# A change to a kernel

A Trainium2 kernel in raw Bass. Each change is traced through the code before it is run; then its result is given, and at the end why.

## The inputs

From the reference program:

~~~python
kernel_name = 'mk_adaln_ffn_d1_seqx_r2_032373'
_drawn_inputs = setup_inputs
def setup_inputs(seed: int=0):
    np.random.seed(seed)
    _w = jnp.asarray
    def _rec_inputs():
        import jax
        import jax.numpy as jnp
        _rk = jax.random.key(seed)
        x = -0.000125 + 0.9999 * jax.random.normal(jax.random.fold_in(_rk, 1), (2, 2048, 512), jnp.float32)
        _lenS = 2048 - jax.random.randint(jax.random.fold_in(_rk, 7), (2,), 0, max(1, 2048 // 4) + 1, jnp.int32)
        _lenS2 = 2048 - jax.random.randint(jax.random.fold_in(_rk, 8), (2,), 0, max(1, 2048 // 4) + 1, jnp.int32)
        cond_1024 = jax.random.uniform(jax.random.fold_in(_rk, 11), (2, 512), jnp.float32, 0.0, 0.999927)
        return (x, cond_1024)
    x, cond_1024 = _rec_inputs()
    def _L0_cond_setup():
        import jax, jax.numpy as jnp
        import numpy as np
        DT = 0.001
        key = jax.random.key(seed)
        k1, k2 = jax.random.split(key)
        inputs = jax.random.normal(k1, (16, 1024, 512), dtype=jnp.float32)
        initial_state = jax.random.uniform(k2, (16, 512), dtype=jnp.float32)
        return {'inputs': inputs, 'initial_state': initial_state}
    _L0_cond_all = _L0_cond_setup()
    _L0_cond_in = {k: v for k, v in _L0_cond_all.items() if k in ()}
    del _L0_cond_all
    def _L0_ffn_setup():
        import jax, jax.numpy as jnp
        import numpy as np
        B, S, D = (4, 1024, 512)
        N_EXPERTS, EXPERT_SIZE = (16, 128)
        WIDTH = N_EXPERTS * EXPERT_SIZE
        key = jax.random.key(seed)
        k_x, k_w1, k_w2, k_g = jax.random.split(key, 4)
        x = jax.random.normal(k_x, (B, S, D), dtype=jnp.float32)
        w1 = jax.random.normal(k_w1, (D, WIDTH), dtype=jnp.float32) / np.sqrt(D).astype(np.float32)
        b1 = jnp.zeros((WIDTH,), dtype=jnp.float32)
        w2 = jax.random.normal(k_w2, (WIDTH, D), dtype=jnp.float32) / np.sqrt(WIDTH).astype(np.float32)
        b2 = jnp.zeros((D,), dtype=jnp.float32)
        return {'x': x, 'w1': w1, 'b1': b1, 'w2': w2, 'b2': b2}
    _L0_ffn_all = _L0_ffn_setup()
    _L0_ffn_in = {k: v for k, v in _L0_ffn_all.items() if k in ('w1', 'b1', 'w2', 'b2')}
    del _L0_ffn_all
    return {'x': x, 'cond_1024': cond_1024, 'L0_ffn_w1': _L0_ffn_in['w1'], 'L0_ffn_b1': _L0_ffn_in['b1'], 'L0_ffn_w2': _L0_ffn_in['w2'], 'L0_ffn_b2': _L0_ffn_in['b2']}
def setup_inputs(seed=0):
    import zlib
    import numpy as np
    out = dict(_drawn_inputs(seed))
    spreads = {'L0_ffn_b1': (0.0, 0.8), 'L0_ffn_b2': (0.0, 0.8)}
    factors = {}
    for name, (base, spread) in spreads.items():
        noise = np.random.default_rng([zlib.crc32(name.encode()), seed]).standard_normal(out[name].shape)
        drawn = base * np.exp(spread * noise) if base else spread * noise
        out[name] = jnp.asarray(drawn.astype(out[name].dtype))
    for name, factor in factors.items():
        out[name] = (out[name] * factor).astype(out[name].dtype)
    return out
~~~

## The kernel

This version passes the check below.

~~~python
from contextlib import ExitStack
import numpy as np
import concourse.bass as bass
from concourse import mybir
ALU = mybir.AluOpType
ACT = mybir.ActivationFunctionType
AX = mybir.AxisListType
F32 = mybir.dt.float32
BF16 = mybir.dt.bfloat16
I32 = mybir.dt.int32
P = 128
DT = 0.001
PER_DT = float(np.float32(1.0 / float(np.float32(DT))))
def spike_ffn(nc, x, cond, w1, b1, w2, b2, spikes_dram, out):
    B, S, D = x.shape
    F = w1.shape[1]
    BLK = S // P
    DC = D // P
    FC = F // P
    SUP = P // BLK
    NT = B * S // P
    ROWS = B * S
    XQ = 4
    TQ = BLK // XQ
    assert BLK == 16 and SUP == 8 and D == 512
    x_blk = x.rearrange("b (p t) d -> b p t d", t=BLK)
    out_blk = out.rearrange("b (p t) d -> b p t d", t=BLK)
    spk_blk = spikes_dram.rearrange("(b p t) d -> b p t d", b=B, t=BLK)
    x_rows = x.rearrange("b s d -> (b s) d")
    out_rows = out.rearrange("b s d -> (b s) d")
    with ExitStack() as ctx:
        def sb(name, shape, dt=F32):
            return ctx.enter_context(nc.sbuf_tensor(name, shape, dt))
        def sem(name):
            return ctx.enter_context(nc.semaphore(name))
        def psum(name):
            return ctx.enter_context(nc.psum_tensor(name, [P, 512], F32))
        x_keep = sb("x_keep", [P, BLK, D])
        acc = [sb(f"acc{b}", [P, BLK, D]) for b in range(B)]
        w1_sb = sb("w1_sb", [P, DC, F])
        w2_sb = sb("w2_sb", [P, FC, D])
        b1_rows = sb("b1_rows", [FC, P])
        b1_col = sb("b1_col", [P, FC])
        relu_b1 = sb("relu_b1", [P, FC])
        b2_all = sb("b2_all", [P, D])
        idle_row = sb("idle_row", [P, D])
        init_all = sb("init_all", [P, B, D])
        ident = sb("ident", [P, P])
        upper = sb("upper", [P, P])
        ones = sb("ones", [P, P])
        block_keep = sb("block_keep", [P, DC * P], BF16)
        group_keep = sb("group_keep", [P, DC * SUP], BF16)
        level1 = sb("level1", [P, DC * P])
        level2 = sb("level2", [P, DC * SUP])
        level2_before = sb("level2_before", [P, DC, SUP + 1])
        block_sum = sb("block_sum", [P, DC, P + 1])
        first_prev = sb("first_prev", [P, D])
        spike_sum = sb("spike_sum", [P, B, BLK])
        active = sb("active", [P, BLK])
        active_run = sb("active_run", [P, BLK])
        rank_f = sb("rank_f", [P, BLK])
        rank_i = sb("rank_i", [P, BLK], I32)
        rank_tile = sb("rank_tile", [P, BLK], I32)
        rank_slot = sb("rank_slot", [P, BLK], I32)
        slot_b = sb("slot_b", [P, BLK], BF16)
        tile_b = sb("tile_b", [P, BLK], BF16)
        active_b = sb("active_b", [P, BLK], BF16)
        iota_i = sb("iota_i", [P, P], I32)
        iota_b = sb("iota_b", [P, P], BF16)
        part_i = sb("part_i", [P, 1], I32)
        part_f = sb("part_f", [P, 1])
        slot_hot = sb("slot_hot", [P, BLK, P], BF16)
        tile_hot = sb("tile_hot", [P, BLK, 3, NT], BF16)
        found = [sb(f"found{b}", [P, 3, NT]) for b in range(B)]
        row_id = sb("row_id", [P, NT])
        missing = sb("missing", [P, NT])
        gather_at = [sb(f"gather_at{b}", [P, NT + 1], I32) for b in range(B)]
        scatter_at = [sb(f"scatter_at{b}", [P, NT], I32) for b in range(B)]
        listed = [sb(f"listed{b}", [P, 1]) for b in range(B)]
        tiles_f = sb("tiles_f", [P, 1])
        tiles_i = [sb(f"tiles_i{b}", [P, 1], I32) for b in range(B)]
        gather_col = [sb(f"gather_col{i}", [P, 1], I32) for i in range(2)]
        scatter_col = sb("scatter_col", [P, 1], I32)
        rows = sb("rows", [P, 4, D])
        spk_rows = [rows[:, i, :] for i in range(2)]
        x_got = [rows[:, 2 + i, :] for i in range(2)]
        spk_t = sb("spk_t", [P, DC, P])
        hidden = sb("hidden", [P, FC, P])
        nearest = [[rows[:, :, :].bitcast(I32),
                    hidden[:, :, :].rearrange("p (t c) k -> p t (c k)", t=4).bitcast(I32)],
                   [acc[0][:, q * TQ:(q + 1) * TQ, :] for q in range(XQ)]]
        near_start = level1[0:1, :].bitcast(I32)
        junk = slot_hot[:, 0:D // P, :]
        ffn = sb("ffn", [P, D])
        ps_turn = psum("ps_turn")
        ps_before = psum("ps_before")
        ps_small = psum("ps_small")
        ps_idle = psum("ps_idle")
        ps_hidden = [psum("ps_hidden0"), psum("ps_hidden1")]
        ps_spk = psum("ps_spk")
        ps_out = psum("ps_out")
        x_in = [[sem(f"x_in{b}_{q}") for q in range(XQ)] for b in range(B)]
        init_in = sem("init_in")
        w1_in = sem("w1_in")
        w2_in = sem("w2_in")
        b1_in = sem("b1_in")
        b2_in = sem("b2_in")
        const_ready = sem("const_ready")
        pool_step = sem("pool_step")
        rates_ready = sem("rates_ready")
        sums_ready = [sem(f"sums_ready{b}") for b in range(B)]
        totals_turned = sem("totals_turned")
        before_ready = sem("before_ready")
        before_turned = sem("before_turned")
        b1_turned = sem("b1_turned")
        b1_ready = sem("b1_ready")
        idle_summed = sem("idle_summed")
        idle_ready = sem("idle_ready")
        idle_added = sem("idle_added")
        idle_stored = [sem(f"idle_stored{b}") for b in range(B)]
        x_again = sem("x_again")
        dve_step = sem("dve_step")
        floors_ready = [sem(f"floors_ready{b}") for b in range(B)]
        sum_ready = sem("sum_ready")
        nearest_ready = sem("nearest_ready")
        pool_spikes = sem("pool_spikes")
        size_summed = sem("size_summed")
        edge_in = [sem(f"edge_in{b}") for b in range(B)]
        spikes_ready = [sem(f"spikes_ready{b}") for b in range(B)]
        spikes_stored = [sem(f"spikes_stored{b}") for b in range(B)]
        row_counts = sem("row_counts")
        row_offsets = sem("row_offsets")
        hots_ready = sem("hots_ready")
        found_ready = sem("found_ready")
        list_ready = sem("list_ready")
        spk_got = [sem(f"spk_got{i}") for i in range(2)]
        xrow_got = [sem(f"xrow_got{i}") for i in range(2)]
        spk_turned = sem("spk_turned")
        spk_copied = sem("spk_copied")
        hidden_summed = sem("hidden_summed")
        hidden_ready = sem("hidden_ready")
        out_summed = sem("out_summed")
        ffn_ready = sem("ffn_ready")
        col_copied = sem("col_copied")
        row_added = sem("row_added")
        ffn_used = sem("ffn_used")
        scattered = sem("scattered")
        block = ctx.enter_context(nc.Block())
        @block.sync
        def _(sp):
            def piece(q):
                return slice(q * TQ, (q + 1) * TQ)
            for q in range(XQ):
                sp.dma_start(x_keep[:, piece(q), :], x_blk[0, :, piece(q), :]).then_inc(x_in[0][q], 16)
            sp.dma_start(b1_rows[:, :], b1.rearrange("(c p) -> c p", p=P)).then_inc(b1_in, 16)
            sp.dma_start(init_all[:, :, :], cond.rearrange("(o b) d -> o b d", o=1).to_broadcast([P, B, D])).then_inc(init_in, 16)
            for q in range(XQ):
                sp.dma_start(acc[1][:, piece(q), :], x_blk[1, :, piece(q), :]).then_inc(x_in[1][q], 16)
            sp.dma_start(w2_sb[:, :, :], w2.rearrange("(c p) d -> p c d", p=P)).then_inc(w2_in, 16)
            sp.dma_start(b2_all[:, :], b2.rearrange("(o d) -> o d", o=1).to_broadcast([P, D])).then_inc(b2_in, 16)
            sp.dma_start(w1_sb[:, :, :], w1.rearrange("(c p) f -> p c f", p=P)).then_inc(w1_in, 16)
            def next_block(b):
                sp.wait_ge(floors_ready[b], 1)
                sp.dma_start(first_prev[1:P, :], acc[b][0:P - 1, BLK - 1, :]).then_inc(edge_in[b], 16)
            next_block(0)
            for q in range(XQ - 1, -1, -1):
                if q > 0:
                    sp.wait_ge(pool_spikes, XQ - q)
                else:
                    sp.wait_ge(spikes_ready[0], 1)
                sp.dma_start(spk_blk[0, :, piece(q), :], acc[0][:, piece(q), :]).then_inc(spikes_stored[0], 16)
            next_block(1)
            for q in range(XQ):
                sp.wait_ge(idle_added, q + 1)
                sp.dma_start(out_blk[0, :, piece(q), :], x_keep[:, piece(q), :]).then_inc(idle_stored[0], 16)
            for q in range(XQ - 1, -1, -1):
                sp.wait_ge(spikes_ready[1], XQ - q)
                sp.dma_start(spk_blk[1, :, piece(q), :], acc[0][:, piece(q), :]).then_inc(spikes_stored[1], 16)
            sp.wait_ge(idle_stored[0], 16 * XQ)
            sp.dma_start(x_keep[:, :, :], x_blk[1]).then_inc(x_again, 16)
            for q in range(XQ):
                sp.wait_ge(idle_added, XQ + q + 1)
                sp.dma_start(out_blk[1, :, piece(q), :], x_keep[:, piece(q), :]).then_inc(idle_stored[1], 16)
            sp.wait_ge(idle_stored[1], 16 * XQ)
        @block.gpsimd
        def _(pool):
            steps = [0]
            def chain(ins):
                steps[0] += 1
                ins.then_inc(pool_step, 1)
                pool.wait_ge(pool_step, steps[0])
            chain(pool.memset(ident[:, :], 0.0))
            chain(pool.memset(ones[:, :], 1.0))
            pool.affine_select(out=ident[:, :], in_=ident[:, :], compare_op=ALU.not_equal, fill=1.0, base=0,
                               pattern=[[-1, P]], channel_multiplier=1).then_inc(const_ready, 1)
            pool.affine_select(out=upper[:, :], in_=ones[:, :], compare_op=ALU.is_gt, fill=0.0, base=0,
                               pattern=[[1, P]], channel_multiplier=-1).then_inc(const_ready, 1)
            pool.iota(iota_i[:, :], pattern=[[1, P]], base=0, channel_multiplier=0).then_inc(const_ready, 1)
            pool.iota(part_i[:, :], pattern=[[1, 1]], base=0, channel_multiplier=1).then_inc(const_ready, 1)
            pool.sem_inc(ffn_used, 1)
            for t in range(1, BLK):
                pool.wait_ge(rates_ready, XQ + t // TQ + 1)
                last = pool.tensor_tensor(acc[1][:, t, :], acc[1][:, t, :], acc[1][:, t - 1, :], ALU.add)
                if t < BLK - 1:
                    chain(last)
            last.then_inc(sums_ready[1], 1)
            for t in range(BLK - 1, TQ - 1, -1):
                pool.wait_ge(floors_ready[0], XQ - (t - 1) // TQ)
                if t == BLK - 1:
                    pool.wait_ge(edge_in[0], 16)
                ins = pool.tensor_tensor(acc[0][:, t, :], acc[0][:, t, :], acc[0][:, t - 1, :], ALU.subtract)
                if t % TQ == 0:
                    ins.then_inc(pool_spikes, 1)
                else:
                    chain(ins)
            pool.wait_ge(list_ready, 1)
            whole = pool.value_load(tiles_i[0][0:1, 0:1], min_val=0, max_val=NT)
            last_row = pool.to_reg(ROWS - 1)
            def gather(b, tile, side):
                pool.tensor_copy(gather_col[side][:, :], gather_at[b][:, bass.ds(tile, 1)]).then_inc(col_copied, 1)
                pool.wait_ge(col_copied, 1)
                pool.sem_clear(col_copied)
                at = bass.IndirectOffsetOnAxis(ap=gather_col[side][:, :], axis=0)
                pool.indirect_dma_start(out=spk_rows[side], out_offset=None,
                                        in_=spikes_dram[0:(b + 1) * S, :], in_offset=at).then_inc(spk_got[side], 16)
                pool.indirect_dma_start(out=x_got[side], out_offset=None,
                                        in_=x_rows, in_offset=at).then_inc(xrow_got[side], 16)
            def finish(b, pair, side, prefetch):
                pool.wait_ge(spk_turned, pair * 2 + side + 1)
                pool.wait_ge(xrow_got[side], pair * 16 + 16)
                pool.tensor_tensor(x_got[side], x_got[side], b2_all[:, :], ALU.add).then_inc(row_added, 1)
                prefetch()
                pool.tensor_copy(scatter_col[:, :], scatter_at[b][:, bass.ds(pair * 2 + side, 1)]).then_inc(row_added, 1)
                pool.wait_ge(row_added, 2)
                pool.wait_ge(ffn_ready, pair * 2 + side + 1)
                pool.tensor_tensor(x_got[side], ffn[:, :], x_got[side], ALU.add).then_inc(row_added, 1)
                pool.wait_ge(row_added, 3)
                pool.sem_clear(row_added)
                pool.sem_inc(ffn_used, 1)
                pool.indirect_dma_start(
                    out=out_rows, out_offset=bass.IndirectOffsetOnAxis(ap=scatter_col[:, :], axis=0),
                    in_=x_got[side], in_offset=None, bounds_check=last_row,
                    oob_is_err=False).then_inc(scattered, 16)
                pool.wait_ge(scattered, pair * 32 + side * 16 + 16)
            pool.wait_ge(spikes_stored[0], 16 * XQ)
            with pool.If(whole > 0):
                gather(0, 0, 0)
            pool.wait_ge(idle_ready, 1)
            pool.wait_ge(b2_in, 16)
            chain(pool.tensor_tensor(idle_row[:, :], idle_row[:, :], b2_all[:, :], ALU.add))
            for t in range(BLK):
                last = pool.tensor_tensor(x_keep[:, t, :], x_keep[:, t, :], idle_row[:, :], ALU.add)
                if t % TQ == TQ - 1:
                    last.then_inc(idle_added, 1)
            pool.wait_ge(idle_stored[0], 16 * XQ)
            with pool.Fori(0, NT // B // 2) as pair:
                for side in range(2):
                    tile = pair * 2 + side
                    def next_tile():
                        with pool.If(tile + 1 < whole):
                            gather(0, tile + 1, 1 - side)
                    with pool.If(tile < whole):
                        finish(0, pair, side, next_tile)
            pool.wait_ge(list_ready, 2)
            tiles = pool.value_load(tiles_i[1][0:1, 0:1], min_val=0, max_val=NT)
            pool.wait_ge(spikes_stored[1], 16 * XQ)
            pool.wait_ge(idle_stored[1], 16 * XQ)
            with pool.Fori(0, NT // 2) as pair:
                for side in range(2):
                    tile = pair * 2 + side
                    def next_tile():
                        with pool.If(tile + 1 < tiles):
                            gather(1, tile + 1, 1 - side)
                    with pool.If(tile >= whole):
                        with pool.If(tile < tiles):
                            with pool.If(tile == whole):
                                gather(1, tile, side)
                            finish(1, pair, side, next_tile)
        @block.scalar
        def _(act):
            for b in range(B):
                src = x_keep if b == 0 else acc[1]
                for q in range(XQ):
                    act.wait_ge(x_in[b][q], 16)
                    act.activation(acc[b][:, q * TQ:(q + 1) * TQ, :], src[:, q * TQ:(q + 1) * TQ, :],
                                   ACT.Relu, scale=DT).then_inc(rates_ready, 1)
                if b == 0:
                    act.wait_ge(b1_turned, 1)
                    act.activation(b1_col[:, :], ps_small[:, 0:FC], ACT.Copy).then_inc(b1_ready, 1)
                    act.wait_ge(b1_ready, 1)
                    act.activation(relu_b1[:, :], b1_col[:, :], ACT.Relu).then_inc(b1_ready, 1)
            for q in range(XQ - 1, -1, -1):
                act.wait_ge(sum_ready, XQ - q)
                if q < 2:
                    act.wait_ge(floors_ready[0], XQ - q - 2)
                act.activation(nearest[0][q % 2], acc[0][:, q * TQ:(q + 1) * TQ, :], ACT.Copy).then_inc(nearest_ready, 1)
            for q in range(XQ - 1, -1, -1):
                if q > 0:
                    act.wait_ge(pool_spikes, XQ - q)
                else:
                    act.wait_ge(spikes_ready[0], 1)
                for t in range((q + 1) * TQ - 1, q * TQ - 1, -1):
                    act.activation(junk, acc[0][:, t, :], ACT.Abs,
                                   accum_out=spike_sum[:, 0, t:t + 1]).then_inc(size_summed, 1)
                    act.wait_ge(size_summed, BLK - t)
                if q == XQ - 1:
                    act.wait_ge(idle_summed, 1)
                    act.activation(idle_row[:, :], ps_idle[:, :], ACT.Copy).then_inc(idle_ready, 1)
            def evacuate(t):
                act.wait_ge(spk_turned, t + 1)
                act.activation(spk_t[:, :, :], ps_spk[:, :], ACT.Copy).then_inc(spk_copied, 1)
                for m in range(FC):
                    act.wait_ge(hidden_summed, t * FC + m + 1)
                    act.activation(hidden[:, m, :], ps_hidden[m % 2][:, 0:P], ACT.Relu,
                                   bias=b1_col[:, m:m + 1], scale=PER_DT).then_inc(hidden_ready, 1)
                act.wait_ge(out_summed, t + 1)
                act.wait_ge(ffn_used, t + 1)
                act.activation(ffn[:, :], ps_out[:, :], ACT.Copy).then_inc(ffn_ready, 1)
            act.wait_ge(list_ready, 1)
            whole = act.value_load(tiles_i[0][0:1, 0:1], min_val=0, max_val=NT)
            with act.Fori(0, NT // B) as t:
                with act.If(t < whole):
                    evacuate(t)
            act.wait_ge(list_ready, 2)
            tiles = act.value_load(tiles_i[1][0:1, 0:1], min_val=0, max_val=NT)
            with act.Fori(0, NT) as t:
                with act.If(t >= whole):
                    with act.If(t < tiles):
                        evacuate(t)
        @block.vector
        def _(dve):
            steps = [0]
            def chain(ins):
                steps[0] += 1
                ins.then_inc(dve_step, 1)
                dve.wait_ge(dve_step, steps[0])
            dve.memset(block_keep[:, :], 1.0)
            chain(dve.memset(group_keep[:, :], 1.0))
            dve.memset(block_keep[:, :].rearrange("p (g k) -> p g k", k=BLK)[:, :, 0:1], 0.0)
            dve.memset(group_keep[:, :].rearrange("p (c g) -> p c g", g=SUP)[:, :, 0:1], 0.0)
            dve.memset(level2_before[:, :, 0:1], 0.0)
            chain(dve.memset(block_sum[:, :, 0:1], 0.0))
            for t in range(1, BLK):
                dve.wait_ge(rates_ready, t // TQ + 1)
                last = dve.tensor_tensor(acc[0][:, t, :], acc[0][:, t, :], acc[0][:, t - 1, :], ALU.add)
                if t < BLK - 1:
                    chain(last)
            last.then_inc(sums_ready[0], 1)
            def block_prefix(b):
                dve.wait_ge(totals_turned, b + 1)
                chain(dve.tensor_tensor_scan(level1[:, :], block_keep[:, :], ps_turn[:, :], 0.0, ALU.mult, ALU.add))
                groups = level1[:, :].rearrange("p (c k) -> p c k", k=BLK)
                chain(dve.tensor_tensor_scan(level2[:, :], group_keep[:, :], groups[:, :, BLK - 1], 0.0,
                                             ALU.mult, ALU.add))
                chain(dve.tensor_copy(level2_before[:, :, 1:SUP + 1], level2[:, :].rearrange("p (c g) -> p c g", g=SUP)))
                if b > 0:
                    dve.wait_ge(before_turned, b)
                dve.tensor_tensor(
                    block_sum[:, :, 1:P + 1].rearrange("p c (g k) -> p c g k", k=BLK),
                    level1[:, :].rearrange("p (c g k) -> p c g k", g=SUP, k=BLK),
                    level2_before[:, :, 0:SUP].rearrange("p c (g o) -> p c g o", o=1).to_broadcast([P, DC, SUP, BLK]),
                    ALU.add).then_inc(before_ready, 1)
            def tokens(b, q):
                return acc[b][:, q * TQ:(q + 1) * TQ, :]
            def four(ap):
                return ap.rearrange("p (o d) -> p o d", o=1).to_broadcast([P, TQ, D])
            def add_before(b, q):
                chain(dve.tensor_tensor(tokens(b, q), tokens(b, q), four(ps_before[:, :]), ALU.add))
                return dve.tensor_tensor(tokens(b, q), tokens(b, q), four(init_all[:, b, :]), ALU.add)
            def floor(b, q, buf):
                chain(dve.tensor_tensor(tokens(b, q), nearest[b][buf], tokens(b, q), ALU.is_gt))
                dve.tensor_tensor(tokens(b, q), nearest[b][buf], tokens(b, q), ALU.subtract).then_inc(floors_ready[b], 1)
            def start_floor(b):
                start = init_all[0:1, b, :]
                chain(dve.tensor_copy(near_start, start))
                chain(dve.tensor_tensor(first_prev[0:1, :], near_start, start, ALU.is_gt))
                chain(dve.tensor_tensor(first_prev[0:1, :], near_start, first_prev[0:1, :], ALU.subtract))
            def list_tokens(b):
                chain(dve.tensor_scalar(active[:, :], spike_sum[:, b, :], 0.0, None, ALU.is_gt))
                dve.tensor_copy(active_b[:, :], active[:, :])
                dve.tensor_tensor_scan(active_run[:, :], ones[:, 0:BLK], active[:, :], 0.0, ALU.mult,
                                       ALU.add).then_inc(row_counts, 1)
                if b == 0:
                    dve.wait_ge(const_ready, 4)
                    dve.tensor_copy(iota_b[:, :], iota_i[:, :])
                    dve.memset(listed[0][:, :], 0.0)
                    chain(dve.tensor_copy(part_f[:, :], part_i[:, :]))
                else:
                    chain(dve.tensor_scalar(part_f[:, :], part_f[:, :], float(P), None, ALU.add))
                dve.wait_ge(row_offsets, b + 1)
                chain(dve.scalar_tensor_tensor(out=rank_f[:, :], in0=active_run[:, :], scalar=ps_small[:, 0:1],
                                               in1=active[:, :], op0=ALU.add, op1=ALU.subtract))
                chain(dve.tensor_scalar(rank_i[:, :], rank_f[:, :], listed[b][:, 0:1], None, ALU.add))
                if b == 0:
                    chain(dve.tensor_copy(listed[1][:, :], ps_small[:, 1:2]))
                else:
                    chain(dve.tensor_scalar(tiles_i[1][:, :], ps_small[:, 1:2], listed[1][:, 0:1], float(P - 1),
                                            ALU.add, ALU.add))
                dve.tensor_scalar(rank_tile[:, :], rank_i[:, :], 7, None, ALU.arith_shift_right)
                chain(dve.tensor_scalar(rank_slot[:, :], rank_i[:, :], P - 1, None, ALU.bitwise_and))
                dve.tensor_copy(tile_b[:, :], rank_tile[:, :])
                chain(dve.tensor_copy(slot_b[:, :], rank_slot[:, :]))
                def over(ap, n):
                    return ap.rearrange("p (t o) -> p t o", o=1).to_broadcast([P, BLK, n])
                def along(ap, n):
                    return ap.rearrange("p (o k) -> p o k", o=1).to_broadcast([P, BLK, n])
                dve.tensor_tensor(slot_hot[:, :, :], over(slot_b[:, :], P), along(iota_b[:, :], P), ALU.is_equal)
                chain(dve.tensor_tensor(tile_hot[:, :, 0, :], over(tile_b[:, :], NT), along(iota_b[:, 0:NT], NT), ALU.is_equal))
                chain(dve.tensor_tensor(tile_hot[:, :, 0, :], tile_hot[:, :, 0, :], over(active_b[:, :], NT), ALU.mult))
                dve.tensor_scalar(tile_hot[:, :, 1, :], tile_hot[:, :, 0, :], part_f[:, 0:1], None, ALU.mult).then_inc(hots_ready, 1)
                dve.tensor_tensor(tile_hot[:, :, 2, :], tile_hot[:, :, 0, :], over(iota_b[:, 0:BLK], NT), ALU.mult).then_inc(hots_ready, 1)
                if b == 0:
                    chain(dve.tensor_copy(tiles_i[0][:, :], listed[1][:, :]))
                chain(dve.tensor_scalar(tiles_i[b][:, :], tiles_i[b][:, :], 7, None, ALU.arith_shift_right))
                dve.wait_ge(found_ready, b + 1)
                in_psum = ps_small[:, 64:64 + 3 * NT].rearrange("p (a k) -> p a k", k=NT)
                if b == 0:
                    chain(dve.tensor_copy(found[0][:, :, :], in_psum))
                else:
                    chain(dve.tensor_tensor(found[1][:, :, :], in_psum, found[0][:, :, :], ALU.add))
                dve.tensor_scalar(missing[:, :], found[b][:, 0, :], -float(ROWS), float(ROWS), ALU.mult, ALU.add)
                chain(dve.scalar_tensor_tensor(out=row_id[:, :], in0=found[b][:, 1, :], scalar=float(BLK),
                                               in1=found[b][:, 2, :], op0=ALU.mult, op1=ALU.add))
                chain(dve.tensor_copy(gather_at[b][:, 0:NT], row_id[:, :]))
                dve.tensor_tensor(scatter_at[b][:, :], missing[:, :], row_id[:, :], ALU.add).then_inc(list_ready, 1)
            block_prefix(0)
            dve.wait_ge(init_in, 16)
            dve.wait_ge(before_turned, 1)
            for q in range(XQ - 1, -1, -1):
                add_before(0, q).then_inc(sum_ready, 1)
                if q < XQ - 1:
                    dve.wait_ge(nearest_ready, XQ - q - 1)
                    floor(0, q + 1, (q + 1) % 2)
            start_floor(0)
            dve.wait_ge(nearest_ready, XQ)
            floor(0, 0, 0)
            dve.wait_ge(floors_ready[0], XQ)
            dve.wait_ge(pool_spikes, XQ - 1)
            for t in range(TQ - 1, 0, -1):
                chain(dve.tensor_tensor(acc[0][:, t, :], acc[0][:, t, :], acc[0][:, t - 1, :], ALU.subtract))
            dve.wait_ge(edge_in[0], 16)
            dve.tensor_tensor(acc[0][:, 0, :], acc[0][:, 0, :], first_prev[:, :], ALU.subtract).then_inc(spikes_ready[0], 1)
            block_prefix(1)
            dve.wait_ge(size_summed, BLK)
            list_tokens(0)
            dve.wait_ge(before_turned, 2)
            dve.wait_ge(spikes_stored[0], 16 * XQ)
            for q in range(XQ - 1, -1, -1):
                chain(add_before(1, q))
                chain(dve.tensor_copy(nearest[1][q].bitcast(I32), tokens(1, q)))
                chain(dve.tensor_tensor(tokens(1, q), nearest[1][q].bitcast(I32), tokens(1, q), ALU.is_gt))
                dve.tensor_tensor(tokens(1, q), nearest[1][q].bitcast(I32), tokens(1, q), ALU.subtract).then_inc(floors_ready[1], 1)
                dve.wait_ge(floors_ready[1], XQ - q)
                if q < XQ - 1:
                    above = slice((q + 1) * TQ, (q + 2) * TQ)
                    below = slice((q + 1) * TQ - 1, (q + 2) * TQ - 1)
                    dve.tensor_tensor(acc[0][:, above, :], acc[1][:, above, :], acc[1][:, below, :],
                                      ALU.subtract).then_inc(spikes_ready[1], 1)
            start_floor(1)
            chain(dve.tensor_tensor(acc[0][:, 1:TQ, :], acc[1][:, 1:TQ, :], acc[1][:, 0:TQ - 1, :], ALU.subtract))
            dve.wait_ge(edge_in[1], 16)
            dve.tensor_tensor(acc[0][:, 0, :], acc[1][:, 0, :], first_prev[:, :], ALU.subtract).then_inc(spikes_ready[1], 1)
            dve.wait_ge(spikes_ready[1], XQ)
            chain(dve.tensor_reduce(spike_sum[:, 1, :], acc[0][:, :, :], AX.X, ALU.max, apply_absolute_value=True))
            list_tokens(1)
            dve.wait_ge(x_again, 16)
            for q in range(XQ):
                piece = x_keep[:, q * TQ:(q + 1) * TQ, :]
                dve.tensor_tensor(piece, piece, four(idle_row[:, :]), ALU.add).then_inc(idle_added, 1)
        @block.tensor
        def _(pe):
            pe.wait_ge(const_ready, 2)
            def turn_totals(b):
                pe.wait_ge(sums_ready[b], 1)
                if b > 0:
                    pe.wait_ge(before_ready, b)
                for c in range(DC):
                    last = pe.transpose(ps_turn[:, c * P:(c + 1) * P], acc[b][:, BLK - 1, c * P:(c + 1) * P], ident[:, :])
                last.then_inc(totals_turned, 1)
            def turn_before(b):
                pe.wait_ge(before_ready, b + 1)
                for c in range(DC):
                    last = pe.transpose(ps_before[:, c * P:(c + 1) * P], block_sum[:, c, 0:P], ident[:, :])
                last.then_inc(before_turned, 1)
            pe.wait_ge(b1_in, 16)
            pe.transpose(ps_small[:, 0:FC], b1_rows[:, :], ident[0:FC, 0:FC]).then_inc(b1_turned, 1)
            turn_totals(0)
            turn_before(0)
            pe.wait_ge(b1_ready, 2)
            pe.wait_ge(w2_in, 16)
            for m in range(FC):
                last = pe.matmul(ps_idle[:, :], relu_b1[:, m:m + 1].to_broadcast([P, P]), w2_sb[:, m, :], start=(m == 0), stop=(m == FC - 1))
            last.then_inc(idle_summed, 1)
            turn_totals(1)
            pe.wait_ge(sum_ready, XQ)
            turn_before(1)
            def list_products(b):
                pe.wait_ge(row_counts, b + 1)
                pe.matmul(ps_small[:, 0:1], upper[:, :], active_run[:, BLK - 1:BLK], start=True, stop=True)
                pe.matmul(ps_small[:, 1:2], ones[:, :], active_run[:, BLK - 1:BLK], start=True, stop=True).then_inc(row_offsets, 1)
                pe.wait_ge(hots_ready, 2 * b + 2)
                for t in range(BLK):
                    last = pe.matmul(ps_small[:, 64:64 + 3 * NT], slot_hot[:, t, :], tile_hot[:, t, :, :].rearrange("p a k -> p (a k)"),
                                     start=(t == 0), stop=(t == BLK - 1))
                last.then_inc(found_ready, 1)
                pe.wait_ge(list_ready, b + 1)
                return pe.value_load(tiles_i[b][0:1, 0:1], min_val=0, max_val=NT)
            def ffn_tile(pair, side):
                pe.wait_ge(spk_got[side], pair * 16 + 16)
                for c in range(DC):
                    last = pe.transpose(ps_spk[:, c * P:(c + 1) * P], spk_rows[side][:, c * P:(c + 1) * P], ident[:, :])
                last.then_inc(spk_turned, 1)
                pe.wait_ge(spk_copied, pair * 2 + side + 1)
                for m in range(FC):
                    if m >= 2:
                        pe.wait_ge(hidden_ready, pair * 2 * FC + side * FC + m - 1)
                    for c in range(DC):
                        last = pe.matmul(ps_hidden[m % 2][:, 0:P], w1_sb[:, c, m * P:(m + 1) * P],
                                         spk_t[:, c, :], start=(c == 0), stop=(c == DC - 1))
                    last.then_inc(hidden_summed, 1)
                for m in range(FC):
                    pe.wait_ge(hidden_ready, pair * 2 * FC + side * FC + m + 1)
                    last = pe.matmul(ps_out[:, :], hidden[:, m, :], w2_sb[:, m, :],
                                     start=(m == 0), stop=(m == FC - 1))
                last.then_inc(out_summed, 1)
            whole = list_products(0)
            pe.wait_ge(w1_in, 16)
            with pe.Fori(0, NT // B // 2) as pair:
                for side in range(2):
                    with pe.If(pair * 2 + side < whole):
                        ffn_tile(pair, side)
            tiles = list_products(1)
            with pe.Fori(0, NT // 2) as pair:
                for side in range(2):
                    with pe.If(pair * 2 + side >= whole):
                        with pe.If(pair * 2 + side < tiles):
                            ffn_tile(pair, side)
def kernel(**inputs):
    import concourse.bacc as bacc
    from concourse.bass_utils import run_bass_kernel_spmd
    nc = bacc.Bacc("TRN2", target_bir_lowering=False, num_devices=1)
    arrays, args = {}, []
    for name in ["x", "cond_1024", "L0_ffn_w1", "L0_ffn_b1", "L0_ffn_w2", "L0_ffn_b2"]:
        a = np.ascontiguousarray(inputs[name])
        arrays[f"in_{name}"] = a
        args.append(nc.dram_tensor(f"in_{name}", a.shape, mybir.dt.from_np(a.dtype), kind="ExternalInput").ap())
    shape = inputs["x"].shape
    spikes = nc.dram_tensor("spikes", (shape[0] * shape[1], shape[2]), F32, kind="Internal").ap()
    out = nc.dram_tensor("out", shape, F32, kind="ExternalOutput").ap()
    spike_ffn(nc, *args, spikes, out)
    r = run_bass_kernel_spmd(nc, [arrays], core_ids=[0])
    return r.results[0]["out"]
~~~

## The check

Each version is built for the chip and then run in the instruction-level simulator with its race detector on. The run must end, and the outputs must be finite and agree with the reference within bounds. A version can fail by a data race, a semaphore race, a deadlock, NaN or inf, wrong values, a read of memory that it has not written, or a refusal by the build. The simulator fills memory that was never written with NaN and refuses most reads of bytes that still belong to an earlier tile.

## Change 1, to the kernel above

~~~diff
--- before.py
+++ after.py
@@ -121,6 +121,7 @@
         x_again = sem("x_again")
         dve_step = sem("dve_step")
         floors_ready = [sem(f"floors_ready{b}") for b in range(B)]
+        edge_copied = sem("edge_copied")
         sum_ready = sem("sum_ready")
         nearest_ready = sem("nearest_ready")
         pool_spikes = sem("pool_spikes")
@@ -145,6 +146,21 @@
         row_added = sem("row_added")
         ffn_used = sem("ffn_used")
         scattered = sem("scattered")
+        def spikes_done(eng, t):
+            if t <= TQ:
+                eng.wait_ge(spikes_ready[0], TQ + 1 - t)
+            else:
+                eng.wait_ge(pool_spikes, BLK - t)
+        def over_tiles(eng, first, end, begin, step):
+            with eng.If(first < end):
+                with eng.Fori(first // 2, (end + 1) // 2) as pair:
+                    for side in range(2):
+                        tile = pair * 2 + side
+                        with eng.If(tile >= first):
+                            with eng.If(tile < end):
+                                with eng.If(tile == first):
+                                    begin(pair, side)
+                                step(tile, pair, side)
         block = ctx.enter_context(nc.Block())
         @block.sync
         def _(sp):
@@ -160,14 +176,15 @@
             sp.dma_start(b2_all[:, :], b2.rearrange("(o d) -> o d", o=1).to_broadcast([P, D])).then_inc(b2_in, 16)
             sp.dma_start(w1_sb[:, :, :], w1.rearrange("(c p) f -> p c f", p=P)).then_inc(w1_in, 16)
             def next_block(b):
-                sp.wait_ge(floors_ready[b], 1)
-                sp.dma_start(first_prev[1:P, :], acc[b][0:P - 1, BLK - 1, :]).then_inc(edge_in[b], 16)
+                if b == 0:
+                    sp.wait_ge(edge_copied, 1)
+                    sp.dma_start(first_prev[1:P, :], ffn[0:P - 1, :]).then_inc(edge_in[0], 16)
+                else:
+                    sp.wait_ge(floors_ready[1], 1)
+                    sp.dma_start(first_prev[1:P, :], acc[1][0:P - 1, BLK - 1, :]).then_inc(edge_in[1], 16)
             next_block(0)
             for q in range(XQ - 1, -1, -1):
-                if q > 0:
-                    sp.wait_ge(pool_spikes, XQ - q)
-                else:
-                    sp.wait_ge(spikes_ready[0], 1)
+                spikes_done(sp, q * TQ)
                 sp.dma_start(spk_blk[0, :, piece(q), :], acc[0][:, piece(q), :]).then_inc(spikes_stored[0], 16)
             next_block(1)
             for q in range(XQ):
@@ -204,17 +221,15 @@
                 if t < BLK - 1:
                     chain(last)
             last.then_inc(sums_ready[1], 1)
-            for t in range(BLK - 1, TQ - 1, -1):
+            for t in range(BLK - 1, TQ, -1):
                 pool.wait_ge(floors_ready[0], XQ - (t - 1) // TQ)
                 if t == BLK - 1:
-                    pool.wait_ge(edge_in[0], 16)
+                    pool.wait_ge(edge_copied, 1)
                 ins = pool.tensor_tensor(acc[0][:, t, :], acc[0][:, t, :], acc[0][:, t - 1, :], ALU.subtract)
-                if t % TQ == 0:
-                    ins.then_inc(pool_spikes, 1)
-                else:
-                    chain(ins)
+                ins.then_inc(pool_spikes, 1)
+                pool.wait_ge(pool_spikes, BLK - t)
             pool.wait_ge(list_ready, 1)
-            whole = pool.value_load(tiles_i[0][0:1, 0:1], min_val=0, max_val=NT)
+            whole = pool.value_load(tiles_i[0][0:1, 0:1], min_val=0, max_val=NT // B)
             last_row = pool.to_reg(ROWS - 1)
             def gather(b, tile, side):
                 pool.tensor_copy(gather_col[side][:, :], gather_at[b][:, bass.ds(tile, 1)]).then_inc(col_copied, 1)
@@ -242,6 +257,16 @@
                     in_=x_got[side], in_offset=None, bounds_check=last_row,
                     oob_is_err=False).then_inc(scattered, 16)
                 pool.wait_ge(scattered, pair * 32 + side * 16 + 16)
+            def scatter_tiles(b, first, end):
+                def begin(pair, side):
+                    if b > 0:
+                        gather(b, pair * 2 + side, side)
+                def step(tile, pair, side):
+                    def next_tile():
+                        with pool.If(tile + 1 < end):
+                            gather(b, tile + 1, 1 - side)
+                    finish(b, pair, side, next_tile)
+                over_tiles(pool, first, end, begin, step)
             pool.wait_ge(spikes_stored[0], 16 * XQ)
             with pool.If(whole > 0):
                 gather(0, 0, 0)
@@ -253,29 +278,12 @@
                 if t % TQ == TQ - 1:
                     last.then_inc(idle_added, 1)
             pool.wait_ge(idle_stored[0], 16 * XQ)
-            with pool.Fori(0, NT // B // 2) as pair:
-                for side in range(2):
-                    tile = pair * 2 + side
-                    def next_tile():
-                        with pool.If(tile + 1 < whole):
-                            gather(0, tile + 1, 1 - side)
-                    with pool.If(tile < whole):
-                        finish(0, pair, side, next_tile)
+            scatter_tiles(0, 0, whole)
             pool.wait_ge(list_ready, 2)
             tiles = pool.value_load(tiles_i[1][0:1, 0:1], min_val=0, max_val=NT)
             pool.wait_ge(spikes_stored[1], 16 * XQ)
             pool.wait_ge(idle_stored[1], 16 * XQ)
-            with pool.Fori(0, NT // 2) as pair:
-                for side in range(2):
-                    tile = pair * 2 + side
-                    def next_tile():
-                        with pool.If(tile + 1 < tiles):
-                            gather(1, tile + 1, 1 - side)
-                    with pool.If(tile >= whole):
-                        with pool.If(tile < tiles):
-                            with pool.If(tile == whole):
-                                gather(1, tile, side)
-                            finish(1, pair, side, next_tile)
+            scatter_tiles(1, whole, tiles)
         @block.scalar
         def _(act):
             for b in range(B):
@@ -294,39 +302,41 @@
                 if q < 2:
                     act.wait_ge(floors_ready[0], XQ - q - 2)
                 act.activation(nearest[0][q % 2], acc[0][:, q * TQ:(q + 1) * TQ, :], ACT.Copy).then_inc(nearest_ready, 1)
+                if q == XQ - 2:
+                    act.wait_ge(floors_ready[0], 1)
+                    act.activation(ffn[:, :], acc[0][:, BLK - 1, :], ACT.Copy).then_inc(edge_copied, 1)
             for q in range(XQ - 1, -1, -1):
-                if q > 0:
-                    act.wait_ge(pool_spikes, XQ - q)
-                else:
-                    act.wait_ge(spikes_ready[0], 1)
                 for t in range((q + 1) * TQ - 1, q * TQ - 1, -1):
+                    spikes_done(act, t)
                     act.activation(junk, acc[0][:, t, :], ACT.Abs,
                                    accum_out=spike_sum[:, 0, t:t + 1]).then_inc(size_summed, 1)
                     act.wait_ge(size_summed, BLK - t)
                 if q == XQ - 1:
                     act.wait_ge(idle_summed, 1)
                     act.activation(idle_row[:, :], ps_idle[:, :], ACT.Copy).then_inc(idle_ready, 1)
-            def evacuate(t):
+            def copy_spikes(t):
                 act.wait_ge(spk_turned, t + 1)
                 act.activation(spk_t[:, :, :], ps_spk[:, :], ACT.Copy).then_inc(spk_copied, 1)
+            def evacuate(t, end):
                 for m in range(FC):
                     act.wait_ge(hidden_summed, t * FC + m + 1)
                     act.activation(hidden[:, m, :], ps_hidden[m % 2][:, 0:P], ACT.Relu,
                                    bias=b1_col[:, m:m + 1], scale=PER_DT).then_inc(hidden_ready, 1)
+                with act.If(t + 1 < end):
+                    copy_spikes(t + 1)
                 act.wait_ge(out_summed, t + 1)
                 act.wait_ge(ffn_used, t + 1)
                 act.activation(ffn[:, :], ps_out[:, :], ACT.Copy).then_inc(ffn_ready, 1)
+            def evacuate_tiles(first, end):
+                with act.If(first < end):
+                    copy_spikes(first)
+                    with act.Fori(first, end) as t:
+                        evacuate(t, end)
             act.wait_ge(list_ready, 1)
-            whole = act.value_load(tiles_i[0][0:1, 0:1], min_val=0, max_val=NT)
-            with act.Fori(0, NT // B) as t:
-                with act.If(t < whole):
-                    evacuate(t)
+            whole = act.value_load(tiles_i[0][0:1, 0:1], min_val=0, max_val=NT // B)
+            evacuate_tiles(0, whole)
             act.wait_ge(list_ready, 2)
-            tiles = act.value_load(tiles_i[1][0:1, 0:1], min_val=0, max_val=NT)
-            with act.Fori(0, NT) as t:
-                with act.If(t >= whole):
-                    with act.If(t < tiles):
-                        evacuate(t)
+            evacuate_tiles(whole, act.value_load(tiles_i[1][0:1, 0:1], min_val=0, max_val=NT))
         @block.vector
         def _(dve):
             steps = [0]
@@ -425,21 +435,23 @@
                 dve.tensor_tensor(scatter_at[b][:, :], missing[:, :], row_id[:, :], ALU.add).then_inc(list_ready, 1)
             block_prefix(0)
             dve.wait_ge(init_in, 16)
+            start_floor(0)
             dve.wait_ge(before_turned, 1)
             for q in range(XQ - 1, -1, -1):
                 add_before(0, q).then_inc(sum_ready, 1)
                 if q < XQ - 1:
                     dve.wait_ge(nearest_ready, XQ - q - 1)
                     floor(0, q + 1, (q + 1) % 2)
-            start_floor(0)
             dve.wait_ge(nearest_ready, XQ)
             floor(0, 0, 0)
             dve.wait_ge(floors_ready[0], XQ)
-            dve.wait_ge(pool_spikes, XQ - 1)
-            for t in range(TQ - 1, 0, -1):
-                chain(dve.tensor_tensor(acc[0][:, t, :], acc[0][:, t, :], acc[0][:, t - 1, :], ALU.subtract))
-            dve.wait_ge(edge_in[0], 16)
-            dve.tensor_tensor(acc[0][:, 0, :], acc[0][:, 0, :], first_prev[:, :], ALU.subtract).then_inc(spikes_ready[0], 1)
+            dve.wait_ge(pool_spikes, BLK - 1 - TQ)
+            for t in range(TQ, -1, -1):
+                if t == 0:
+                    dve.wait_ge(edge_in[0], 16)
+                before = acc[0][:, t - 1, :] if t > 0 else first_prev[:, :]
+                dve.tensor_tensor(acc[0][:, t, :], acc[0][:, t, :], before, ALU.subtract).then_inc(spikes_ready[0], 1)
+                dve.wait_ge(spikes_ready[0], TQ + 1 - t)
             block_prefix(1)
             dve.wait_ge(size_summed, BLK)
             list_tokens(0)
@@ -462,11 +474,11 @@
             dve.tensor_tensor(acc[0][:, 0, :], acc[1][:, 0, :], first_prev[:, :], ALU.subtract).then_inc(spikes_ready[1], 1)
             dve.wait_ge(spikes_ready[1], XQ)
             chain(dve.tensor_reduce(spike_sum[:, 1, :], acc[0][:, :, :], AX.X, ALU.max, apply_absolute_value=True))
-            list_tokens(1)
             dve.wait_ge(x_again, 16)
             for q in range(XQ):
                 piece = x_keep[:, q * TQ:(q + 1) * TQ, :]
                 dve.tensor_tensor(piece, piece, four(idle_row[:, :]), ALU.add).then_inc(idle_added, 1)
+            list_tokens(1)
         @block.tensor
         def _(pe):
             pe.wait_ge(const_ready, 2)
@@ -486,55 +498,60 @@
             pe.transpose(ps_small[:, 0:FC], b1_rows[:, :], ident[0:FC, 0:FC]).then_inc(b1_turned, 1)
             turn_totals(0)
             turn_before(0)
+            turn_totals(1)
             pe.wait_ge(b1_ready, 2)
             pe.wait_ge(w2_in, 16)
             for m in range(FC):
                 last = pe.matmul(ps_idle[:, :], relu_b1[:, m:m + 1].to_broadcast([P, P]), w2_sb[:, m, :], start=(m == 0), stop=(m == FC - 1))
             last.then_inc(idle_summed, 1)
-            turn_totals(1)
             pe.wait_ge(sum_ready, XQ)
             turn_before(1)
-            def list_products(b):
+            def count_products(b):
                 pe.wait_ge(row_counts, b + 1)
                 pe.matmul(ps_small[:, 0:1], upper[:, :], active_run[:, BLK - 1:BLK], start=True, stop=True)
                 pe.matmul(ps_small[:, 1:2], ones[:, :], active_run[:, BLK - 1:BLK], start=True, stop=True).then_inc(row_offsets, 1)
+            def list_products(b):
                 pe.wait_ge(hots_ready, 2 * b + 2)
                 for t in range(BLK):
                     last = pe.matmul(ps_small[:, 64:64 + 3 * NT], slot_hot[:, t, :], tile_hot[:, t, :, :].rearrange("p a k -> p (a k)"),
                                      start=(t == 0), stop=(t == BLK - 1))
                 last.then_inc(found_ready, 1)
+            def tile_count(b):
                 pe.wait_ge(list_ready, b + 1)
-                return pe.value_load(tiles_i[b][0:1, 0:1], min_val=0, max_val=NT)
-            def ffn_tile(pair, side):
+                return pe.value_load(tiles_i[b][0:1, 0:1], min_val=0, max_val=NT if b else NT // B)
+            def turn_spikes(pair, side):
                 pe.wait_ge(spk_got[side], pair * 16 + 16)
                 for c in range(DC):
                     last = pe.transpose(ps_spk[:, c * P:(c + 1) * P], spk_rows[side][:, c * P:(c + 1) * P], ident[:, :])
                 last.then_inc(spk_turned, 1)
-                pe.wait_ge(spk_copied, pair * 2 + side + 1)
+            def ffn_tile(tile, pair, side, end):
+                pe.wait_ge(spk_copied, tile + 1)
                 for m in range(FC):
                     if m >= 2:
-                        pe.wait_ge(hidden_ready, pair * 2 * FC + side * FC + m - 1)
+                        pe.wait_ge(hidden_ready, tile * FC + m - 1)
                     for c in range(DC):
                         last = pe.matmul(ps_hidden[m % 2][:, 0:P], w1_sb[:, c, m * P:(m + 1) * P],
                                          spk_t[:, c, :], start=(c == 0), stop=(c == DC - 1))
                     last.then_inc(hidden_summed, 1)
+                with pe.If(tile + 1 < end):
+                    turn_spikes(pair + side, 1 - side)
                 for m in range(FC):
-                    pe.wait_ge(hidden_ready, pair * 2 * FC + side * FC + m + 1)
+                    pe.wait_ge(hidden_ready, tile * FC + m + 1)
                     last = pe.matmul(ps_out[:, :], hidden[:, m, :], w2_sb[:, m, :],
                                      start=(m == 0), stop=(m == FC - 1))
                 last.then_inc(out_summed, 1)
-            whole = list_products(0)
+            def ffn_tiles(first, end):
+                def turn_first(pair, side):
+                    turn_spikes(pair, side)
+                over_tiles(pe, first, end, turn_first, lambda tile, pair, side: ffn_tile(tile, pair, side, end))
+            count_products(0)
+            list_products(0)
+            whole = tile_count(0)
             pe.wait_ge(w1_in, 16)
-            with pe.Fori(0, NT // B // 2) as pair:
-                for side in range(2):
-                    with pe.If(pair * 2 + side < whole):
-                        ffn_tile(pair, side)
-            tiles = list_products(1)
-            with pe.Fori(0, NT // 2) as pair:
-                for side in range(2):
-                    with pe.If(pair * 2 + side >= whole):
-                        with pe.If(pair * 2 + side < tiles):
-                            ffn_tile(pair, side)
+            ffn_tiles(0, whole)
+            count_products(1)
+            list_products(1)
+            ffn_tiles(whole, tile_count(1))
 def kernel(**inputs):
     import concourse.bacc as bacc
     from concourse.bass_utils import run_bass_kernel_spmd
~~~

### Trace

1. Hunks in order.
- New semaphore `edge_copied`; helpers `spikes_done(eng, t)` and `over_tiles`.
- SP: `next_block(0)` sources `ffn[0:P - 1, :]`; the spike stores wait through `spikes_done`.
- Pool: the spike loop shrinks to t=15..5, with `pool_spikes` counted per token; `whole` gets max 16; tile loops go through `scatter_tiles`.
- ACT: copy of `acc[0][:, 15, :]` into `ffn`; per-token waits; `copy_spikes` is split from `evacuate`; loops get register bounds.
- DVE: `start_floor(0)` moves up; the loop t=4..0 increments `spikes_ready[0]`; `list_tokens(1)` moves after the idle adds.
- PE: `turn_totals(1)` precedes the `ps_idle` matmuls; `turn_spikes` of the next tile precedes the `ps_out` matmuls.

2. Token counts. Pool runs t=15..5, which is 11 increments of `pool_spikes`: t=15 gives 1, t=12 gives 4, t=8 gives 8, t=5 gives 11. Each is followed by `pool.wait_ge(pool_spikes, BLK - t)`. DVE waits for `BLK - 1 - TQ` = 11, then t=4 gives `spikes_ready[0]` 1 and t=0 gives 5. `spikes_done` asks for 4 at t=12, 8 at t=8, 11 at t=5, then `spikes_ready[0]` 1 at t=4 and 5 at t=0. These agree.

3. Does the SP store of piece 1 (tokens 4..7), waiting only on `spikes_ready[0]` 1, race with Pool's tokens 5..7? DVE incremented it after seeing `pool_spikes` 11, so those writes precede it. Piece 0 needs 5, the last DVE token. Closed.

4. Neighbour tokens. Pool at t=5 waits `floors_ready[0]` for 4-(4//4)=3, and piece 1 is the third piece floored. It reads `acc[0][:, 4, :]`, which DVE overwrites only after 11. DVE at t=4 reads token 3 after `floors_ready[0]` 4. At t=12 Pool reads token 11 and needs 4-(11//4)=2. Every subtraction sees the floored, not yet differenced, neighbour.

5. Edge copy. ACT at q=3 writes `nearest[0][1]`, at q=2 `nearest[0][0]` after `sum_ready` 2, then waits `floors_ready[0]` 1. Can this lock? DVE adds q=3, adds q=2, waits `nearest_ready` 1 (already given) and floors piece 3. It needs nothing later from ACT. ACT copies token 15 to `ffn`. Pool waits `edge_copied` before overwriting token 15, and SP waits on it before reading `ffn`. All partitions of `ffn` are written before rows 0..126 are read. No cycle.

6. Who next writes `ffn`? ACT's tile evacuation, behind `list_ready` 1. DVE gives that after `edge_in[0]` 16, so the DMA has landed. The `first_prev` rows 1..127 rewritten by `next_block(1)` come after SP's `spikes_ready[0]` 5, hence after the DVE read at t=0. Ordered.

7. Earlier `start_floor(0)`. `near_start` is `level1[0:1, :]`, and the last instruction of `block_prefix(0)` reads `level1` with only `.then_inc(before_ready, 1)`. Formerly `before_turned` 1 stood between; now only `init_in` does. Is this write after read a fault? Both are DVE. The Trainium skill's VectorE page has a strict in-order engine in which the drain begins after the last input is consumed; the hazard it measures is read after write. The overwrite cannot overtake the read. Whether a detector wants a semaphore there is tested by a same-engine case in the first kernel: Pool's t=12 had only `then_inc(pool_spikes, 1)` and t=11 then overwrote token 11, which t=12 reads; the `floors_ready[0]` wait between them did not depend on t=12. That pattern ran under the detector, so both the engine order and the detector evidence point to no failure. A small residual stays, since Pool is not DVE. `first_prev[0:1]` and the DMA rows are disjoint, and `init_all` is waited for.

8. `turn_totals(1)` earlier. It overwrites `ps_turn` after `before_ready` 1, given after the chained scan that read it. It needs `sums_ready[1]`, which comes from Pool after `rates_ready` 8; ACT gets there after `b1_turned`, PE's first transpose. `idle_summed` later serves ACT only after its q=3 sums, which PE does not wait on here. `turn_before(1)` still waits `sum_ready` 4. No cycle.

9. PE pipeline for tile t. First trip t=0: `turn_first` waits `spk_got[0]` 16, `spk_turned` 1; ACT's `copy_spikes(0)` gives `spk_copied` 1; sixteen hidden groups; then `turn_spikes(0, 1)` waits `spk_got[1]` 16. Does Pool supply tile 1 without `ffn_ready` 1? `finish` waits `spk_turned` 1 and `xrow_got`, adds b2, and calls `prefetch()` before `pool.wait_ge(ffn_ready, ...)`. Yes. Middle trip t=5 (pair 2, side 1): the next is `turn_spikes(3, 0)`, waiting 64 on `spk_got[0]`, the fourth gather there, tile 6. Pool reaches it after `finish` of tile 4, which needs `ffn_ready` 5. PE had already issued `ps_out` of tile 4 before entering tile 5, and ACT copied it. Last trip: `tile + 1 < end` is false on all three engines. No lock.

10. Buffers of that pipeline.
- `ps_spk`: PE waited `spk_copied` t+1 before writing t+1.
- `spk_t`: ACT rewrites it after `hidden_summed` t*16+16, all its readers.
- `hidden`: ACT starts t+1 after `out_summed` t+1.
- `ps_hidden`: m=0,1 of t+1 come after PE's `hidden_ready` t*16+16.
- `spk_rows[1 - side]`: refilled after `spk_turned` t+1, past its reader t-1.
- `x_got[1 - side]`: its scatter was waited for in the previous `finish`.
The eight banks stay distinct, so PE turning into `ps_spk` meets no reader there.

11. Batch change with `whole`=3 for instance: side 0 holds two gathers and side 1 one. Tile 3 is pair 1, side 1, waiting 32: correct. `over_tiles` runs pairs 3//2=1 to (end+1)//2, skips tile 2 by `tile >= first`, and starts at 3. With `whole`=16 the first pair is 8, count 8 on side 0, waiting 144: correct. An empty range is excluded by `eng.If(first < end)`. `whole` is at most 2048>>7 = 16, matching the new maximum, since batch 0 counts full tiles only.

12. Indices. With end 32 the last pair is 15, tile 31, within `scatter_at`'s 32 columns; `gather_at` has 33. Register bounds in `Fori`, `first // 2`, and an empty `If(tile == first)` body on Pool for b=0 are new to this kernel. The Trainium skill does not say how the builder treats them, so some build risk remains.

13. `list_tokens(1)` later. DVE now waits `x_again` first. SP reaches that load after `spikes_ready[1]` 4 (given) and `idle_stored[0]`, fed by Pool's idle adds, which precede Pool's tile loop and need only batch 0. Pool's `list_ready` 2 wait is not needed for any of this. `idle_added` 5..8 come after `x_again`, hence after SP saw 4. `spike_sum[:, 1, :]` is chained. PE's `row_counts` 2 follows without a cycle.

14. Weighing. No certain fault was found. Possible ones are the builder's handling of register loop bounds or the empty body, and the same-engine overwrite of `level1`. The riskiest new dependence is PE waiting for the next gather before `ps_out`; `prefetch()` placed before `pool.wait_ge(ffn_ready, ...)` closes it. The forecast is a pass.

Verdict before the run: it passes the check (chance of passing: 83 in 100).

### Result

The version failed with a data race.

~~~text
RaceCondition: Single-core race (core 0)
WRITE(level1) without proper synchronization with prior op READ(level1) which is DVE instruction #25, but this WRITE is only synchronized with DVE instructions through #24.
Prior Instruction I-887 : DVE TensorTensor wait:S[dve_step]>=19 out=[dt.float32@block_sum_set+1:[[516, 128], [129, 4], [1, 128]]] in=[dt.float32@level1_set:[[512, 128], [1, 512]], dt.float32@level2_before_set:[[36, 128], [9, 4], [1, 8], [0, 16]]] op=AluOpType.add  update:S[before_ready]++1
Current Instruction I-889 : DVE TensorCopy wait:S[init_in]>=16 out=[dt.int32@level1_set:[[512, 1], [1, 512]]] in=[dt.float32@init_all_set:[[1024, 1], [1, 512]]]  update:S[dve_step]++1
~~~

## Trying a fix

Step 7 of the trace found this place but judged it safe. The earlier READ(level1), I-887, is the last add of `block_prefix(0)`, DVE #25; the current WRITE, I-889, is the `near_start` copy, synchronized only through #24 because nothing awaits `before_ready` 1.

~~~diff
--- before.py
+++ after.py
@@ -436,4 +436,5 @@
             block_prefix(0)
             dve.wait_ge(init_in, 16)
+            dve.wait_ge(before_ready, 1)
             start_floor(0)
             dve.wait_ge(before_turned, 1)
~~~

The add of `block_prefix(0)` itself raises `before_ready` to 1, so the new wait orders its read of `level1` before the `near_start` copy. PE gives the second increment's inputs later, and DVE issues that add after this wait, so the count is safe and no cycle arises. `start_floor(1)` follows `before_turned` 2 and needs no wait. What remains is a second fault in the restructured tile loops that the early stop hid; their counts and buffers appear ordered. Chance of passing: 86 in 100.

The patched version passed the check.

The pass confirms that the missing wait was the fault; the version was not run on a chip. The wait cures it and gives up only the overlap of the `near_start` copy with the `block_sum` add. "nothing awaits `before_ready` 1" is too wide: PE does, in `pe.wait_ge(before_ready, b + 1)`; no DVE wait did. Placing `start_floor(0)` after `before_turned` 1 would also mend it; that takes back part of the move, since the call stood after the loop over `q` before the change.

## Why change 1 failed

The message shows the rule for such a pair: a DVE overwrite of bytes that an earlier DVE instruction reads, made by an instruction that does not read those bytes itself, needs a semaphore path from that read, or an explicit drain between the two. Before the change, `dve.wait_ge(before_turned, 1)` gave one through PE. On a chip, the Trainium skill's PSUM page calls the VectorE queue strict FIFO, and its VectorE page measures stale data for read after write. This overwrite was not tried on a chip; harm looks unlikely.

The trace in hindsight. Step 7 went wrong. It found the exact pair and the lost `before_turned` wait, then closed it with "The overwrite cannot overtake the read". The VectorE page calls the drain a start-to-start gap and not a data-visibility fence, and adds that a next op that is not held starts earlier, so the drain is no ground for that sentence. Strict FIFO is stated on the PSUM and TensorE pages, as an order of the queue.

The second support was the Pool pair, t=12 then t=11. Those lines do lack a completion wait and did pass, but carrying that over to the `near_start` copy was an assumption, and the message shows that it fails there. Why the Pool pair was accepted is not shown.

A count over the printed code gave the answer: the last `chain` before the copy stops one instruction short of the `block_sum` add, and `init_in` comes from a DMA. The missing semaphore path was therefore certain, yet step 14 listed it as merely possible.

Steps 5 and 9, on the edge copy and the tile pipeline, hold. The builder risk of step 12 did not appear: the patched version keeps those register-bounded loops and passed.

To carry over. When a DVE instruction is moved ahead of a cross-engine wait, check whether that wait was the only semaphore path covering an earlier unchained DVE read of the bytes it overwrites, including through an alias such as `near_start`. A pair of in-place Pool subtractions that passed the check is not evidence for a plain overwrite such as the `near_start` copy.
